# A change to a kernel

A Trainium2 kernel in Tile for eight cores. Each change is traced through the code before it is run; then its result is given, and at the end why.

## The inputs

From the reference program:

~~~python
kernel_name = 'mk_decoder_preln_d1_seqx_r4_f9f6ab'
~~~

The reference program's inputs, by name, type and shape, before any split over the cores:

~~~text
x: bfloat16 [8, 256, 256]
ctx_1024: bfloat16 [8, 256, 256]
L0_attn_Wq: bfloat16 [256, 256]
L0_attn_bq: bfloat16 [256]
L0_attn_Wk: bfloat16 [256, 256]
L0_attn_bk: bfloat16 [256]
L0_attn_Wv: bfloat16 [256, 256]
L0_attn_bv: bfloat16 [256]
L0_attn_Wo: bfloat16 [256, 256]
L0_attn_bo: bfloat16 [256]
L0_xattn_Wq: bfloat16 [256, 256]
L0_xattn_Wk: bfloat16 [256, 256]
L0_xattn_Wv: bfloat16 [256, 256]
L0_xattn_Wfc: bfloat16 [256, 256]
L0_ffn_gamma: bfloat16 [256]
L0_ffn_beta: bfloat16 [256]
L0_ffn_Wg: bfloat16 [8, 256]
L0_ffn_W1: bfloat16 [8, 256, 1024]
L0_ffn_b1: bfloat16 [8, 1024]
L0_ffn_W2: bfloat16 [8, 1024, 256]
L0_ffn_b2: bfloat16 [8, 256]
~~~

## The kernel

This version passes the check below.

~~~python
import numpy as np
import ml_dtypes
from concourse import bass, mybir
from concourse.libnrt import TRN2_NUM_CORES_PER_NODE as NODE
from concourse.libnrt import PhysicalAddress, get_dma_mask_from_physical, logical_to_physical_core_id
from concourse.kernels.custom_comms.operand import DstId, remote_transfer
F32 = mybir.dt.float32
BF = mybir.dt.bfloat16
I32 = mybir.dt.int32
U32 = mybir.dt.uint32
AF = mybir.ActivationFunctionType
OP = mybir.AluOpType
AX = mybir.AxisListType
ET = mybir.EngineType
P = 128
EPS = 1e-5
W = 256
def input_shard_spec():
    ax = ("core_a", "core_b", "hbm")
    return {"x": (ax, None, None), "ctx_1024": (ax, None, None)}
def kernel(tc, ins, outs):
    nc = tc.nc
    with (
        tc.sbuf_pool(name="sb", bufs=1) as sb,
        tc.sbuf_pool(name="rot", bufs=4) as rot,
        tc.psum_pool(name="ps", bufs=6) as ps,
    ):
        body(tc, nc, ins, outs[0], sb, rot, ps)
def body(tc, nc, ins, out, sb, rot, ps):
    V, S, G, T, SY = nc.vector, nc.scalar, nc.gpsimd, nc.tensor, nc.sync
    g = lambda n: ins["L0_" + n]
    cb_ = np.zeros((P, 392), np.float32)
    cb_[:, 0:128] = np.eye(128)
    cb_[:, 128:256] = np.kron(np.eye(8), np.ones((16, 16)))
    cb_[:, 256:264] = np.kron(np.eye(8), np.ones((16, 1)))
    cb_[:, 264:392] = np.triu(np.ones((128, 128)), 1)
    cdram = nc.inline_tensor(cb_.astype(ml_dtypes.bfloat16), name="consts_bf")
    def bank(dt=F32, shape=None):
        return ps.tile(shape or [P, 512], dt, name="bank", tag="bank")
    def ld(eng, name, shape, src, dt=BF):
        t = sb.tile(shape, dt, name=name)
        eng.dma_start(out=t[:], in_=src)
        return t
    nat = lambda ap: ap.rearrange("(t p) d -> p t d", p=P)
    row = lambda ap: ap.rearrange("(o d) -> o d", o=1)
    S.preload_act_table_set("natural_log_exp_and_others")
    pid = nc.partition_id()
    with tc.manual_schedule():
        def ldT(name, src):
            t = sb.tile([P, 2, 256], BF, name=name)
            SY.dma_start_transpose(out=t[:], in_=src)
            return t
        xs = ld(SY, "xs", [P, 2, 256], nat(ins["x"][0, :, :]))
        cst = ld(S, "cst", [P, 392], cdram[:, :])
        ident, ltri = cst[:, 0:128], cst[:, 264:392]
        wk_n = ld(SY, "wk_n", [P, 2, 256], nat(g("attn_Wk")[:, :]))
        wv_n = ld(SY, "wv_n", [P, 2, 256], nat(g("attn_Wv")[:, :]))
        wq_n = ld(SY, "wq_n", [P, 2, 256], nat(g("attn_Wq")[:, :]))
        cx = ld(SY, "cx", [P, 2, 256], nat(ins["ctx_1024"][0, :, :]))
        wkv = sb.tile([P, 2, 2, 256], BF, name="wkv")
        SY.dma_start(out=wkv[:, :, 0, :], in_=nat(g("xattn_Wk")[:, :]))
        SY.dma_start(out=wkv[:, :, 1, :], in_=nat(g("xattn_Wv")[:, :]))
        wo_n = ld(SY, "wo_n", [P, 2, 256], nat(g("attn_Wo")[:, :]))
        woT = ldT("woT", g("attn_Wo")[:, :])
        qm = sb.tile([P, 2, 256], BF, name="qm")
        SY.dma_start(out=qm[:], in_=nat(g("xattn_Wq")[:, :]))
        wfc = sb.tile([P, 2, 272], BF, name="wfc")
        SY.dma_start(out=wfc[:, :, 0:256], in_=nat(g("xattn_Wfc")[:, :]))
        ones = sb.tile([P, 512], BF, name="ones")
        V.memset(ones[:], 1.0)
        brow = sb.tile([P, 4, 256], BF, name="brow")
        V.memset(brow[:], 0.0)
        vin = sb.tile([P, 256], BF, name="vin")
        V.memset(vin[:], 0.0)
        b2n = sb.tile([P, 256], BF, name="b2n")
        V.memset(b2n[:], 0.0)
        b1t = sb.tile([P, 8, P], BF, name="b1t")
        V.memset(b1t[:], 0.0)
        def brow_ld(i, n):
            G.dma_start(out=brow[0:1, i, :], in_=row(g(n)[:]))
        brow_ld(0, "attn_bk")
        brow_ld(2, "attn_bv")
        brow_ld(1, "attn_bq")
        w1 = [sb.tile([P, 2, 1024], BF, name=f"w1_{e}") for e in range(8)]
        w2 = [sb.tile([P, 8, 256], BF, name=f"w2_{e}") for e in range(8)]
        def w2_ld(e, fs):
            SY.dma_start(out=w2[e][:, fs, :], in_=g("ffn_W2")[e, :, :].rearrange("(k p) d -> p k d", p=P)[:, fs, :])
        for e in range(8):
            SY.dma_start(out=w1[e][:], in_=g("ffn_W1")[e, :, :].rearrange("(k p) f -> p k f", p=P))
            if e > 0:
                w2_ld(e - 1, slice(0, 8))
        w2_ld(7, slice(0, 4))
        w2_ld(7, slice(4, 8))
        onef = sb.tile([P, P], F32, name="onef")
        V.memset(onef[:], 1.0)
        ye = [sb.tile([P, 2, W], BF, name=f"ye{i}") for i in range(2)]
        yT = sb.tile([P, 2, 512 + W], BF, name="yT")
        hh = [sb.tile([P, 8, W], BF, name=f"hh{i}") for i in range(2)]
        every = sb.tile([P, 8, 512], BF, name="every")
        fsel = sb.tile([P, 8, W], BF, name="fsel")
        def warm(n):
            pw = bank()
            for _ in range(n):
                T.matmul(pw[:], ones[:, 0:P], ones[:], start=True, stop=True)
        def T2(name, w=256, dt=BF):
            return sb.tile([P, 2, w], dt, name=name)
        mhalf = sb.tile([P, 2], F32, name="mhalf")
        G.memset(mhalf[:], -0.5)
        def cb(name, val):
            t = sb.tile([P, 1], F32, name=name)
            V.memset(t[:], float(val))
            return t[:]
        LN16 = float(0.5 * np.log(65536.0))
        c_eps, c_eps10, c_den = cb("c_eps", EPS), cb("c_eps10", 1e-10 / 1.00001), cb("c_den", 1e-6)
        def rsq(dst, src, bias, tag):
            l = rot.tile(list(src.shape), F32, name="l", tag="rsq" + tag)
            S.activation(l[:], src, AF.Ln, bias=bias)
            S.activation(dst, l[:], AF.Exp, scale=-0.5)
        def transp(src):
            pt = bank(BF, [P, 2, 256])
            for t in range(2):
                for k in range(2):
                    T.transpose(pt[:, k, t * P:(t + 1) * P], src[:, t, k * P:(k + 1) * P], ident)
            return pt
        warm(6)
        mv = sb.tile([P, 2, 2], F32, name="mv")
        rstd = sb.tile([P, 2], F32, name="rstd")
        h, xc = T2("h"), T2("xc")
        hT = sb.tile([P, 2, 2, P], BF, name="hT")
        wkT = T2("wkT")
        sts = []
        for t in range(2):
            st = rot.tile([P, 6], F32, name="st")
            V.bn_stats(st[:], xs[:, t, :])
            sts.append(st)
        for t in range(2):
            V.bn_aggr(mv[:, t, :], sts[t][:])
        rsq(rstd[:], mv[:, :, 1], c_eps, "a")
        brow_ld(3, "attn_bo")
        G.dma_start(out=vin[0:8, :], in_=g("ffn_Wg")[:, :])
        G.dma_start(out=vin[8:9, :], in_=row(g("ffn_gamma")[:]))
        G.dma_start(out=vin[9:10, :], in_=row(g("ffn_beta")[:]))
        G.dma_start(out=b2n[0:8, :], in_=g("ffn_b2")[:, :])
        G.dma_start(out=b1t[0:8, :, :], in_=g("ffn_b1")[:, :].rearrange("e (k f) -> k e f", f=P))
        for t in range(2):
            V.tensor_scalar(xc[:, t, :], xs[:, t, :], mv[:, t, 0:1], None, OP.subtract)
        wqT, wvT, cT = T2("wqT"), T2("wvT"), T2("cT")
        pt = transp(wk_n)
        S.copy(wkT[:], pt[:])
        ptv = transp(wv_n)
        for t in range(2):
            V.tensor_scalar(h[:, t, :], xc[:, t, :], rstd[:, t:t + 1], None, OP.mult)
        for t in range(2):
            ph_ = bank(BF, [P, 2, P])
            for k in range(2):
                T.transpose(ph_[:, k, :], h[:, t, k * P:(k + 1) * P], ident)
            (V.tensor_copy if t == 0 else S.copy)(hT[:, t, :, :], ph_[:])
        S.copy(wvT[:], ptv[:])
        pt = transp(wq_n)
        V.tensor_copy(wqT[:], pt[:])
        small = ps.tile([P, 256], F32, name="small", tag="small", bufs=1)
        iota = sb.tile([P, W], BF, name="iota")
        G.iota(iota[:], pattern=[[1, W]], base=1, channel_multiplier=0, allow_small_or_imprecise_dtypes=True)
        o1 = ones[:, 0:P]
        kr, ke, vs, qr, qe = T2("kr"), T2("ke"), T2("vs"), T2("qr"), T2("qe")
        m_ = sb.tile([P, 256], F32, name="phi_m")
        r_ = sb.tile([P, 256], F32, name="phi_r")
        rq = T2("phi_q", dt=F32)
        pk = []
        for t in range(2):
            pk.append(bank())
            for k in range(2):
                T.matmul(pk[t][:, 0:256], hT[:, t, k, :], wkT[:, k, :], start=(k == 0), stop=False)
            T.matmul(pk[t][:, 0:256], o1, brow[:, 0, :], start=False, stop=True)
        ptc = transp(cx)
        pv = [bank(F32, [P, 256]) for _ in range(2)]
        for t in range(2):
            for k in range(2):
                T.matmul(pv[t][:], hT[:, t, k, :], wvT[:, k, :], start=(k == 0), stop=False)
            T.matmul(pv[t][:], o1, brow[:, 2, :], start=False, stop=True)
        for k in range(2):
            for c in range(2):
                T.matmul(small[:, k:k + 1], wo_n[:, c, k * P:(k + 1) * P], ones[:, 0:1], start=(c == 0), stop=(c == 1))
        pq = [bank(F32, [P, 256]) for _ in range(2)]
        for m in range(2):
            for k in range(2):
                T.matmul(pq[m][:], wqT[:, k, m * P:(m + 1) * P], hT[:, :, k, :], start=(k == 0), stop=False)
            T.matmul(pq[m][:], brow[:, 1, m * P:(m + 1) * P], ones[:, 0:256], start=False, stop=True)
        wom = sb.tile([P, 2], F32, name="wom")
        boc, bocc = sb.tile([P, 2], F32, name="boc"), sb.tile([P, 2], F32, name="bocc")
        cols = sb.tile([P, 2, 10], F32, name="cols")
        V.tensor_scalar(m_[:], pk[0][:, 0:256], 0.0, None, OP.min)
        S.activation(r_[:], pk[1][:, 0:256], AF.Relu, scale=-1.0)
        V.tensor_scalar(kr[:, 0, :], pk[0][:, 0:256], 0.0, None, OP.max)
        S.activation(ke[:, 0, :], m_[:], AF.Exp)
        S.activation(ke[:, 1, :], r_[:], AF.Exp, scale=-1.0)
        V.tensor_scalar(kr[:, 1, :], pk[1][:, 0:256], 0.0, None, OP.max)
        V.tensor_copy(vs[:, 0, :], pv[0][:])
        S.copy(vs[:, 1, :], pv[1][:])
        V.tensor_copy(cT[:], ptc[:])
        for m in range(2):
            S.activation(rq[:, m, :], pq[m][:], AF.Relu, scale=-1.0)
        for m in range(2):
            S.activation(qe[:, m, :], rq[:, m, :], AF.Exp, scale=-1.0)
        V.tensor_scalar(wom[:], small[:, 0:2], 1.0 / 256, None, OP.mult)
        V.tensor_scalar(qr[:, 0, :], pq[0][:], 0.0, None, OP.max)
        S.activation(qr[:, 1, :], pq[1][:], AF.Relu)
        bob = sb.tile([P, 2], BF, name="bob")
        wocT = T2("wocT")
        G.tensor_scalar(wocT[:, 0, :], woT[:, 0, :], wom[:, 0:1], None, OP.subtract)
        kvm, kz = T2("kvm", P), T2("kz", P)
        pz = ps.tile([P, 2, P], F32, name="pz", tag="acc", bufs=1)
        kparts = [(x, t) for t in range(2) for x in (kr, ke)]
        for m in range(2):
            for i, (x, t) in enumerate(kparts):
                T.matmul(small[:, 44 + m:45 + m], x[:, t, m * P:(m + 1) * P], ones[:, 0:1], start=(i == 0), stop=(i == 3))
        zs = sb.tile([P, 2], F32, name="zs")
        V.tensor_copy(zs[:], small[:, 44:46])
        mask = cst[:, 128:256]
        for m in range(2):
            V.tensor_scalar(kz[:, m, :], mask, zs[:, m:m + 1], None, OP.mult)
        for m in range(2):
            mm = slice(m * P, (m + 1) * P)
            for i, (x, t) in enumerate(kparts):
                T.matmul(pz[:, m, :], x[:, t, mm], vs[:, t, mm], start=(i == 0), stop=(i == 3))
        for k in range(2):
            T.matmul(small[:, 16 + k * 10:26 + k * 10], vin[:, k * P:(k + 1) * P], ident[:, 0:10], start=True, stop=True)
            T.matmul(small[:, 36 + k:37 + k], brow[:, 3, k * P:(k + 1) * P], ident[:, 0:1], start=True, stop=True)
        V.tensor_copy(cols[:], small[:, 16:36].rearrange("p (k e) -> p k e", k=2))
        V.tensor_copy(boc[:], small[:, 36:38])
        V.tensor_copy(bob[:], boc[:])
        wfT = T2("wfT")
        ptf = transp(wfc)
        S.copy(wfT[:], ptf[:])
        pd = bank(F32, [P, 2, 256])
        for m in range(2):
            for x in (qe, qr):
                T.matmul(pd[:, m, :], kz[:, m, :], x[:, m, :], start=(x is qe), stop=(x is qr))
        den, rd = T2("den", dt=F32), T2("rd", dt=F32)
        for m in range(2):
            S.activation(den[:, m, :], pd[:, m, :], AF.Ln, bias=c_den)
        for m in range(2):
            S.activation(rd[:, m, :], den[:, m, :], AF.Exp, scale=-1.0)
        for m in range(2):
            V.tensor_tensor(kvm[:, m, :], pz[:, m, :], mask, OP.mult)
        gam = sb.tile([P, 2], F32, name="gam")
        gb = sb.tile([P, 2, 17], F32, name="gb")
        G.memset(gb[:, :, 8:9], -1.0 / 4096)
        G.tensor_scalar(gam[:], cols[:, :, 8], float(1.00001 ** -0.5), None, OP.mult)
        bet = cols[:, :, 9]
        for k in range(2):
            G.tensor_scalar(gb[:, k, 0:8], cols[:, k, 0:8], gam[:, k:k + 1], None, OP.mult)
            G.tensor_scalar(gb[:, k, 9:17], cols[:, k, 0:8], cols[:, k, 9:10], None, OP.mult)
        pc = [bank(), None]
        def ctx_kv(t):
            for k in range(2):
                T.matmul(pc[t][:], cT[:, k, t * P:(t + 1) * P], wkv[:, k, :, :].rearrange("p a b -> p (a b)"), start=(k == 0), stop=(k == 1))
        ctx_kv(0)
        pn = bank(F32, [P, 2, 256])
        for m in range(2):
            for x in (qe, qr):
                T.matmul(pn[:, m, :], kvm[:, m, :], x[:, m, :], start=(x is qe), stop=(x is qr))
        for k in range(2):
            T.matmul(small[:, 40:41], o1, bob[:, k:k + 1], start=(k == 0), stop=(k == 1))
        pc[1] = bank()
        ctx_kv(1)
        nk = sb.tile([P, 2], F32, name="nk")
        nkm = sb.tile([P, 2], F32, name="nkm")
        rk = sb.tile([P, 2], BF, name="rk")
        vvs = [rot.tile([P, 256], F32, name="vv") for _ in range(2)]
        V.tensor_copy(vvs[0][:], pc[0][:, 256:512])
        for t in range(2):
            junk = rot.tile([P, 256], F32, name="junk")
            S.activation(junk[:], pc[t][:, 0:256], AF.Square, accum_out=nk[:, t:t + 1])
        S.copy(vvs[1][:], pc[1][:, 256:512])
        oT, prod = T2("oT"), T2("prod")
        gT = sb.tile([P, 2, 2, 17], BF, name="gT")
        V.tensor_scalar(wocT[:, 1, :], woT[:, 1, :], wom[:, 1:2], None, OP.subtract)
        V.scalar_tensor_tensor(bocc[:], small[:, 40:41].to_broadcast([P, 2]), -1.0 / 256, boc[:], OP.mult, OP.add)
        for m in range(2):
            V.tensor_tensor(oT[:, m, :], pn[:, m, :], rd[:, m, :], OP.mult)
        V.tensor_copy(gT[:, 0, :, :], gb[:])
        V.tensor_tensor(gT[:, 1, :, :], gb[:], gT[:, 0, :, :], OP.subtract)
        xT, xsq = T2("x1cT"), T2("xsq")
        pxs = []
        for c in range(2):
            px = bank()
            for t in range(2):
                T.matmul(px[:, t * P:(t + 1) * P], xc[:, t, c * P:(c + 1) * P], ident, start=(t == 0), stop=False, skip_group_check=True)
            pxs.append(px)
        pa = [ps.tile([P, 256], F32, name="pa", tag="acc", bufs=1), None]
        def y1_part(t):
            T.matmul(pa[t][:], ident, xs[:, t, :], start=True, stop=False, skip_group_check=True)
            T.matmul(pa[t][:], ident, cx[:, t, :], start=False, stop=False, skip_group_check=True)
            T.matmul(pa[t][:], o1, brow[:, 3, :], start=False, stop=False, skip_group_check=True)
        def y1_attn(t):
            for m in range(2):
                T.matmul(pa[t][:], oT[:, m, t * P:(t + 1) * P], woT[:, m, :], start=False, stop=(m == 1), skip_group_check=True)
        for m in range(2):
            for c in range(2):
                T.matmul(pxs[c][:, 0:256], wocT[:, m, c * P:(c + 1) * P], oT[:, m, :], start=False, stop=(m == 1), skip_group_check=True)
        y1_part(0)
        gsb = sb.tile([P, 8], F32, name="gsb")
        cbias = sb.tile([P, 8], F32, name="cbias")
        for j in range(2):
            for k in range(2):
                T.matmul(small[:, 48:65], o1, gT[:, j, k, :], start=(j + k == 0), stop=(j + k == 2))
        for m in range(2):
            for j in range(2):
                for k in range(2):
                    T.matmul(small[:, 66 + m * 9:75 + m * 9], wfT[:, k, m * P:(m + 1) * P], gT[:, j, k, 0:9], start=(j + k == 0), stop=(j + k == 2))
        for k in range(2):
            T.matmul(small[:, 208 + k * 8:216 + k * 8], b2n[:, k * P:(k + 1) * P], ident[:, 0:8], start=True, stop=True)
        for y in ye:
            G.memset(y[:], 0.0)
        G.tensor_scalar(nkm[:], nk[:], 1e-24, None, OP.max)
        G.tensor_tensor(rk[:], nkm[:], mhalf[:], OP.pow)
        V.tensor_scalar(xT[:, 0, :], pxs[0][:, 0:256], bocc[:, 0:1], None, OP.add)
        S.activation(xT[:, 1, :], pxs[1][:, 0:256], AF.Identity, bias=bocc[:, 1:2])
        V.tensor_tensor(prod[:, 0, :], pc[0][:, 0:256], vvs[0][:], OP.mult)
        V.tensor_tensor(prod[:, 1, :], pc[1][:, 0:256], vvs[1][:], OP.mult)
        V.tensor_tensor(xsq[:, 0, :], xT[:, 0, :], xT[:, 0, :], OP.mult)
        S.activation(xsq[:, 1, :], xT[:, 1, :], AF.Square)
        x2 = T2("x2", dt=F32)
        y1 = T2("y1", dt=F32)
        z = T2("z")
        mv2 = sb.tile([P, 2, 2], F32, name="mv2")
        nq = sb.tile([P, 2], F32, name="nq")
        rn = sb.tile([P, 2], F32, name="rn")
        s2 = sb.tile([P, 2], F32, name="s2")
        s3 = sb.tile([P, 2], F32, name="s3")
        lg = T2("lg", 8, F32)
        r0 = T2("r0", 9, F32)
        poq = [bank() for _ in range(2)]
        qsq, qk = T2("qsq"), T2("qk")
        for m in range(2):
            for c in range(2):
                T.matmul(poq[m][:, 0:256], qm[:, c, m * P:(m + 1) * P], xT[:, c, :], start=(c == 0), stop=(c == 1))
        for m in range(2):
            S.activation(qsq[:, m, :], poq[m][:, 0:256], AF.Square)
        for m in range(2):
            for t in range(2):
                T.matmul(pxs[0][:, 260 + m:261 + m], prod[:, t, m * P:(m + 1) * P], rk[:, t:t + 1], start=(t == 0), stop=(t == 1))
        V.tensor_copy(wfc[:, :, 256:265], small[:, 66:84].rearrange("p (m e) -> p m e", m=2))
        V.tensor_scalar(gsb[:], small[:, 48:56], 16.0, None, OP.mult)
        kvc = sb.tile([P, 2], F32, name="kvc")
        V.tensor_copy(kvc[:], pxs[0][:, 260:262])
        for u in range(2):
            for c in range(2):
                T.matmul(pxs[1][:, 256 + u:257 + u], xsq[:, c, u * P:(u + 1) * P], ones[:, 0:1], start=(c == 0), stop=(c == 1))
        ve1 = sb.tile([P, 2], F32, name="ve1")
        V.tensor_copy(cbias[:], small[:, 57:65])
        V.tensor_scalar(ve1[:], pxs[1][:, 256:258], 1.0 / 256, EPS, OP.mult, OP.add)
        V.tensor_scalar(qk[:, 0, :], poq[0][:, 0:256], kvc[:, 0:1], None, OP.mult)
        S.activation(qk[:, 1, :], poq[1][:, 0:256], AF.Copy, scale=kvc[:, 1:2])
        y1_attn(0)
        for u in range(2):
            for m in range(2):
                T.matmul(pxs[0][:, 256 + u:257 + u], qsq[:, m, u * P:(u + 1) * P], ones[:, 0:1], start=(m == 0), stop=(m == 1))
        V.scalar_tensor_tensor(nq[:], ve1[:], 1e-24, pxs[0][:, 256:258], OP.mult, OP.max)
        G.tensor_tensor(rn[:], nq[:], mhalf[:], OP.pow)
        sy0 = sb.tile([P, 1], F32, name="sy0")
        S.activation(y1[:, 0, :], pa[0][:], AF.Identity, accum_out=sy0[:])
        pom = bank(F32, [P, 2, 256])
        pa[1] = bank(F32, [P, 256])
        y1_part(1)
        for t in range(2):
            for m in range(2):
                T.matmul(pom[:, t, :], qk[:, m, t * P:(t + 1) * P], wfc[:, m, 0:256], start=(m == 0), stop=(m == 1))
        prm = poq[1][:, 256:274].rearrange("p (t e) -> p t e", t=2)
        for t in range(2):
            tt = slice(t * P, (t + 1) * P)
            for m in range(2):
                T.matmul(prm[:, t, :], qk[:, m, tt], wfc[:, m, 256:265], start=(m == 0), stop=(m == 1))
        y1_attn(1)
        S.copy(y1[:, 1, :], pa[1][:])
        G.tensor_copy(fsel[:], ident[:, 0:8].unsqueeze(2).to_broadcast([P, 8, W]))
        pr = small[:, 112:130].rearrange("p (t e) -> p t e", t=2)
        for t in range(2):
            tt = slice(t * P, (t + 1) * P)
            for j in range(2):
                for k in range(2):
                    T.matmul(pr[:, t, :], cT[:, k, tt], gT[:, j, k, 0:9], start=(j + k == 0), stop=False)
            for j in range(2):
                for k in range(2):
                    T.matmul(pr[:, t, :], xT[:, k, tt], gT[:, j, k, 0:9], start=False, stop=(j + k == 2))
        warm(9)
        st = rot.tile([P, 6], F32, name="st")
        nm = sb.tile([P, 2], F32, name="nm")
        V.tensor_scalar(nm[:, 1:2], sy0[:], -1.0 / 4096, None, OP.mult)
        V.scalar_tensor_tensor(x2[:, 0, :], pom[:, 0, :], rn[:, 0:1], y1[:, 0, :], OP.mult, OP.add)
        V.scalar_tensor_tensor(nm[:, 0:1], prm[:, 0, 8:9], rn[:, 0:1], nm[:, 1:2], OP.mult, OP.add)
        V.scalar_tensor_tensor(x2[:, 1, :], pom[:, 1, :], rn[:, 1:2], y1[:, 1, :], OP.mult, OP.add)
        junk = rot.tile([P, 256], F32, name="junk")
        S.activation(junk[:], x2[:, 0, :], AF.Square, scale=1.0 / 16, bias=nm[:, 0:1], accum_out=mv2[:, 0, 1:2])
        V.tensor_copy(r0[:], pr)
        V.bn_stats(st[:], x2[:, 1, :])
        V.scalar_tensor_tensor(r0[:, 0, :], prm[:, 0, :], rn[:, 0:1], r0[:, 0, :], OP.mult, OP.add)
        V.bn_aggr(mv2[:, 1, :], st[:])
        rsq(s2[:], mv2[:, :, 1], c_eps10, "b")
        V.scalar_tensor_tensor(r0[:, 1, :], prm[:, 1, :], rn[:, 1:2], r0[:, 1, :], OP.mult, OP.add)
        for t in range(2):
            V.scalar_tensor_tensor(r0[:, t, 0:8], gsb[:], r0[:, t, 8:9], r0[:, t, 0:8], OP.mult, OP.add)
        mx = T2("mx", 8, F32)
        ix = T2("ix", 8, U32)
        io8 = sb.tile([P, 8], F32, name="io8")
        V.tensor_scalar(io8[:], iota[:, 0:8], -1.0, None, OP.add)
        for t in range(2):
            V.scalar_tensor_tensor(lg[:, t, :], r0[:, t, 0:8], s2[:, t:t + 1], cbias[:], OP.mult, OP.add)
        nmn, nms = sb.tile([P, 2], F32, name="nmn"), sb.tile([P, 2], F32, name="nms")
        G.tensor_scalar(nmn[:, 0:1], nm[:, 0:1], 16.0, None, OP.mult)
        G.tensor_scalar(nmn[:, 1:2], mv2[:, 1, 0:1], -1.0, None, OP.mult)
        G.tensor_tensor(nms[:], nmn[:], s2[:], OP.mult)
        S.activation(z[:, 0, :], x2[:, 0, :], AF.Identity, scale=s2[:, 0:1], bias=nms[:, 0:1])
        S.preload_act_table_set("gelu_apprx_tanh_and_others")
        G.tensor_scalar(z[:, 1, :], x2[:, 1, :], s2[:, 1:2], nms[:, 1:2], OP.mult, OP.add)
        a3 = sb.tile([P, 2], F32, name="a3")
        c3 = sb.tile([P, 2], F32, name="c3")
        G.tensor_scalar(a3[:], mv2[:, :, 1], EPS, None, OP.add)
        G.tensor_tensor(s3[:], a3[:], mhalf[:], OP.pow)
        G.tensor_scalar(a3[:], s3[:], 1.0, None, OP.add)
        G.tensor_tensor(c3[:], s3[:], nmn[:], OP.mult)
        for t in range(2):
            V.max(mx[:, t, :], lg[:, t, :])
        for t in range(2):
            V.max_index(ix[:, t, :], mx[:, t, :], lg[:, t, :])
        io8b = io8[:].unsqueeze(1).unsqueeze(1).to_broadcast([P, 2, 2, 8])
        oh = sb.tile([P, 2, 2, 8], BF, name="oh")
        V.tensor_tensor(oh[:], io8b, ix[:, :, 0:2].rearrange("p t j -> p j t").unsqueeze(3).to_broadcast([P, 2, 2, 8]), OP.is_equal)
        cs = T2("cs", 24)
        sel = cs[:, :, 16:24]
        V.tensor_tensor(sel, oh[:, 0, :, :], oh[:, 1, :, :], OP.add)
        pp = small[:, 160:208]
        pcnt = bank()
        for j in range(2):
            for t in range(2):
                T.matmul(pcnt[:, 0:8], ones[:, 0:P], oh[:, j, t, :], start=(j + t == 0), stop=(j + t == 2))
        for j in range(2):
            T.matmul(pp[:, 0:16], ltri, oh[:, j, :, :].rearrange("p t e -> p (t e)"), start=(j == 0), stop=False)
        for j in range(2):
            T.matmul(pp[:, 8:16], ones[:, 0:P], oh[:, j, 0, :], start=False, stop=(j == 1))
        pos = T2("pos", 8, F32)
        ci = sb.tile([1, 8], I32, name="ci")
        ci2 = sb.tile([1, 8], I32, name="ci2")
        V.tensor_scalar(ci[0:1, 0:8], pcnt[0:1, 0:8], 1.0, None, OP.max)
        V.scalar_tensor_tensor(pos[:], pp[:, 0:16].rearrange("p (t e) -> p t e", t=2), 1.0, sel, OP.add, OP.mult)
        warm(3)
        WHY = "sums of 0/1 selections of this core's 256 tokens"
        engs = {"pe": (T, ET.PE), "act": (S, ET.Activation), "dve": (V, ET.DVE)}
        r1, r2 = {}, {}
        def load_counts(key):
            eng, et = engs[key]
            k1, kw, k2 = eng.to_reg(1), eng.to_reg(W), eng.to_reg(2)
            _, cnt = nc.values_load_multi_w_load_instructions(ci[0:1, :], engines=[et], min_val=1, max_val=256, skip_runtime_bounds_check_because=WHY)
            for e in range(8):
                r1[key, e], r2[key, e] = eng.shape_register(e), eng.shape_register(8 + e)
            u = [(k1, k1)] * 3
            def move(*es):
                eng.move_shape(
                    [r[key, e] for e in es for r in (r1, r2)],
                    [s for e in es for s in ([(k1, cnt[e])] + u, [(k1, cnt[e]), (kw, k2)] + u[:2])],
                )
            def rest():
                for e in (1, 3, 5):
                    move(e, e + 1)
                move(7)
            move(0)
            return rest
        def d1(ap, key, e):
            return ap.shape_from_register(r1[key, e])
        def d2(ap, key, e):
            return ap.shape_from_register(r2[key, e])
        acc = [None, None]
        def onehot(e, eng):
            pm_ = rot.tile([P, 2, W], BF, name="pm", bufs=8)
            for t in range(2):
                eng.tensor_scalar(pm_[:, t, :], iota[:], pos[:, t, e:e + 1], None, OP.is_equal)
            return pm_
        def gather_mm(e, pm_):
            px = [bank(F32, [P, W]) for _ in range(2)]
            for k in range(2):
                for t in range(2):
                    T.matmul(d1(px[k][:], "pe", e), z[:, t, k * P:(k + 1) * P], d1(pm_[:, t, :], "pe", e), start=(t == 0), stop=(t == 1))
            return px
        def gather_ev(e, px):
            xg = rot.tile([P, 2, W], BF, name="xg", bufs=2)
            V.tensor_scalar(d1(xg[:, 0, :], "dve", e), d1(px[0][:], "dve", e), gam[:, 0:1], bet[:, 0:1], OP.mult, OP.add)
            S.activation(d1(xg[:, 1, :], "act", e), d1(px[1][:], "act", e), AF.Identity, scale=gam[:, 1:2], bias=bet[:, 1:2])
            return xg
        def l1(e, xg, b):
            ph = bank(F32, [P, 2, W])
            T.matmul(d2(ph[:], "pe", e), b1t[:, e, :], d2(fsel[:, 2 * b:2 * b + 2, :], "pe", e), start=True, stop=False, skip_group_check=True)
            for j in range(2):
                f = 2 * b + j
                for k in range(2):
                    T.matmul(d1(ph[:, j, :], "pe", e), w1[e][:, k, f * P:(f + 1) * P], d1(xg[:, k, :], "pe", e), start=False, stop=(k == 1), skip_group_check=True)
            S.activation(d2(hh[e % 2][:, 2 * b:2 * b + 2, :], "act", e), d2(ph[:], "act", e), AF.Gelu_apprx_tanh)
        def l2(e, py, d):
            for f in range(8):
                T.matmul(d1(py[d], "pe", e), w2[e][:, f, d * P:(d + 1) * P], d1(hh[e % 2][:, f, :], "pe", e), start=(f == 0), stop=(f == 7))
        def y_ev(e, py, d):
            if (e, d) == (6, 1):
                V.tensor_scalar(d1(ye[0][:, 1, :], "dve", 6), d1(py[1], "dve", 6), b2c[:, 1, 6:7], None, OP.add)
            else:
                S.activation(d1(ye[e % 2][:, d, :], "act", e), d1(py[d], "act", e), AF.Identity, bias=b2c[:, d, e:e + 1])
        def place(e):
            V.tensor_copy(yT[:, :, bass.ds(off[e], W)], ye[e % 2][:])
        ys = sb.tile([P, 4, 256], BF, name="ys")
        GT = sb.tile([P, 4, 2, P], BF, name="GT")
        ex = T2("ex", 8, F32)
        ssum = sb.tile([P, 2], F32, name="ssum")
        dn = sb.tile([P, 2], F32, name="dn")
        gt = sb.tile([P, 2, 2], F32, name="gt")
        posc = sb.tile([P, 2, 2, 2], F32, name="posc")
        pw = [T2(f"pw{i}", W) for i in range(2)]
        res0, res1 = sb.tile([P, 256], F32, name="res0"), sb.tile([P, 256], BF, name="res1")
        b2c = T2("b2c", 8, F32)
        def prefix():
            for t in range(2):
                V.tensor_tensor_scan(cs[:, t, 0:7], ones[:, 0:7], cs[:, t, 15:22], 0.0, OP.mult, OP.add)
        th = T2("th", 8, F32)
        def softmax_a():
            V.tensor_tensor(th[:], mx[:], mx[:, :, 0:1].to_broadcast([P, 2, 8]), OP.subtract)
        def softmax_b():
            V.tensor_scalar(ex[:], th[:], -1.0, 1.0, OP.mult, OP.add)
            V.reciprocal(ex[:], ex[:])
            V.scalar_tensor_tensor(ex[:], th[:], 1.0, ex[:], OP.add, OP.mult)
            V.tensor_reduce(ssum[:], ex[:], AX.X, OP.add)
        def gates_a():
            offs = sb.tile([P, 8], F32, name="offs")
            pq2 = T2("pq2", 8, F32)
            pr2 = sb.tile([P, 2, 2, 8], F32, name="pr2")
            V.scalar_tensor_tensor(dn[:], ssum[:], 1e-9, ex[:, :, 1], OP.mult, OP.add)
            V.tensor_copy(offs[:], pp[:, 24:32])
            V.tensor_scalar(dn[:], dn[:], 1.0, None, OP.add)
            V.tensor_tensor(pq2[:], pos[:], offs[:].unsqueeze(1).to_broadcast([P, 2, 8]), OP.add)
            V.reciprocal(gt[:, 0, :], dn[:])
            for j in range(2):
                V.tensor_tensor(pr2[:, j, :, :], pq2[:], oh[:, j, :, :], OP.mult)
            V.tensor_tensor(gt[:, 1, :], gt[:, 0, :], ex[:, :, 1], OP.mult)
            V.tensor_reduce(posc[:, 0, :, :], pr2[:], AX.X, OP.add)
            V.tensor_scalar(posc[:, 1, :, :], posc[:, 0, :, :], -256.0, None, OP.add)
        def scat(i, t):
            if True:
                tmp = rot.tile([P, 2, W], BF, name="ptmp", bufs=4)
                for j in range(2):
                    V.tensor_scalar(tmp[:, j, :], iota[:], posc[:, i, j, t:t + 1], gt[:, j, t:t + 1], OP.is_equal, OP.mult)
                G.tensor_tensor(pw[i][:, t, :], tmp[:, 0, :], tmp[:, 1, :], OP.add)
        def scat_t(i):
            pt = bank(BF, [P, 2, 2, P])
            for j in range(2):
                for t in range(2):
                    T.transpose(pt[:, j, t, :], pw[i][:, t, j * P:(j + 1) * P], ident)
            S.copy(GT[:, 2 * i:2 * i + 2, :, :], pt[:])
        def accum(t, j, src, start=False, stop=False):
            T.matmul(acc[t][:], GT[:, j, t, :], src, start=start, stop=stop, skip_group_check=True)
        V.memset(cs[:, :, 7:8], 0.0)
        V.tensor_copy(cs[:, :, 15:16], cs[:, :, 23:24])
        pm = [None] * 8
        pm[0] = onehot(0, V)
        rest = load_counts("pe")
        px = gather_mm(0, pm[0])
        warm(1)
        rest()
        rest = load_counts("dve")
        rest_a = load_counts("act")
        xg = gather_ev(0, px)
        rest()
        rest_a()
        pm[1] = onehot(1, V)
        pm[2] = onehot(2, V)
        for e in range(4, 8):
            pm[e] = onehot(e, G)
        G.memset(every[:, 0, 0:16], 0.0)
        for e in range(8):
            l1(e, xg, 0)
            l1(e, xg, 1)
            if e < 7:
                px = gather_mm(e + 1, pm[e + 1])
                xgn = gather_ev(e + 1, px)
            if e == 0:
                V.tensor_copy(b2c[:], small[:, 208:224].rearrange("p (k e) -> p k e", k=2))
                prefix()
                softmax_a()
            if e == 1:
                S.activation(th[:], th[:], AF.Tanh, scale=0.5)
                pm[3] = onehot(3, V)
            if e == 2:
                softmax_b()
            if e == 3:
                gates_a()
            if e in (4, 5):
                for t in range(2):
                    scat(e - 4, t)
            if e == 5:
                for t in range(2):
                    G.tensor_scalar((res0, res1)[t][:], x2[:, t, :], a3[:, t:t + 1], c3[:, t:t + 1], OP.mult, OP.add)
            if e == 6:
                scat_t(0)
            if e > 0:
                if e < 7:
                    py2 = bank(F32, [P, 2, W])
                    py = [py2[:, d, :] for d in range(2)]
                else:
                    py = [bank(F32, [P, W])[:] for _ in range(2)]
                l2(e - 1, py, 0)
            if e < 7:
                l1(e, xg, 2)
            if e == 1:
                for t in range(2):
                    T.matmul(pp[:, 24:32], ones[:, 0:P], cs[:, t, 0:8], start=(t == 0), stop=(t == 1))
                V.tensor_copy(ci2[0:1, :], pp[0:1, 24:32])
                _, off = nc.values_load_multi_w_load_instructions(ci2[0:1, :], engines=[ET.DVE], min_val=0, max_val=512, skip_runtime_bounds_check_because=WHY)
            if e > 0:
                l2(e - 1, py, 1)
                for d in range(2):
                    y_ev(e - 1, py, d)
                place(e - 1)
            if e == 7:
                l1(e, xg, 2)
            l1(e, xg, 3)
            if e == 6:
                scat_t(1)
            xg = xgn
        for t in range(2):
            acc[t] = ps.tile([P, 256], F32, name="acc", tag=("acc", "small")[t], bufs=1)
        fin = T2("fin")
        def back(pt, j, d):
            T.transpose(pt[:, d * P:(d + 1) * P], yT[:, d, j * P:(j + 1) * P], ident)
        pb = bank(BF, [P, 2, 256])
        py7 = [bank(F32, [P, W]) for _ in range(2)]
        for fs in (range(4), range(4, 8)):
            for d in range(2):
                for f in fs:
                    T.matmul(d1(py7[d][:], "pe", 7), w2[7][:, f, d * P:(d + 1) * P], d1(hh[1][:, f, :], "pe", 7), start=(f == 0), stop=(f == 7))
        for j in range(2):
            for d in range(2):
                back(pb[:, j, :], 2 + j, d)
        T.matmul(acc[1][:], ident, res1[:], start=True, stop=False, skip_group_check=True)
        S.activation(d1(yT[:, 0, 0:W], "act", 7), d1(py7[0][:], "act", 7), AF.Identity, bias=b2c[:, 0, 7:8])
        V.tensor_scalar(d1(yT[:, 1, 0:W], "dve", 7), d1(py7[1][:], "dve", 7), b2c[:, 1, 7:8], None, OP.add)
        pbs = [bank(BF, [P, 256]) for _ in range(2)]
        for d in range(2):
            for j in range(2):
                back(pbs[j], j, d)
        S.copy(ys[:, 2, :], pb[:, 0, :])
        V.tensor_copy(ys[:, 3, :], pb[:, 1, :])
        for t in range(2):
            for j in (2, 3):
                accum(t, j, ys[:, j, :], start=(t == 0 and j == 2))
        S.copy(ys[:, 0, :], pbs[0][:])
        V.tensor_copy(ys[:, 1, :], pbs[1][:])
        for t in range(2):
            for j in range(2):
                accum(t, j, ys[:, j, :], stop=(j == 1))
            if t == 0:
                V.tensor_tensor(fin[:, 0, :], acc[0][:], res0[:], OP.add)
            else:
                S.copy(fin[:, 1, :], acc[1][:])
    with tc.collective(replica_groups=[list(range(8))], shared_outs=[every[:]], sems=7) as cc:
        send_to_rank0(tc, cc, every, fin)
    store = lambda eng, b, src: eng.dma_start(out=out[b, :, :].rearrange("(t p) d -> p t d", p=P), in_=src)
    with tc.If(pid == 0):
        store(SY, 0, fin[:])
        for b in (1, 2, 3, 7, 4, 5, 6):
            store(SY if b in (1, 3, 4, 6) else S, b, every[:, b, :].rearrange("p (t d) -> p t d", t=2))
def send_to_rank0(tc, cc, every, fin):
    phys = lambda lg, slot: logical_to_physical_core_id(lg, slot, trn_type="TRN2")
    alike = all(phys(k, 0) == phys(k, 1) for k in range(NODE))
    for arm in tc.SwitchCoreId([ET.Pool], n=NODE if alike else 4 * NODE):
        slot = 0 if alike else arm.node_id_4 & 1
        lg = arm.logical % NODE
        rank = lg % 8
        first = lg - rank
        mask = lambda r: get_dma_mask_from_physical(phys(first + r, slot), phys(first, slot))
        if rank == 0:
            cc.wait_entry_barrier(synchronizes=[every[:]])
            for r in range(1, 8):
                cc.wait_inc(cc.sems[r - 1], bin(mask(r)).count("1"), acquire=[every[:, r, :]])
        else:
            to = PhysicalAddress.from_phys(phys(first, slot))
            cc.remote_dma_fused([
                remote_transfer(
                    dst_ids=[DstId(rid=to.rid, pnc=to.pnc)],
                    dma_engine_mask=mask(rank),
                    remote_sem=cc.sems[rank - 1].sem,
                    src=fin[:].rearrange("p t d -> p (t d)"),
                    dst=every[:, rank, :],
                )
            ])
~~~

## The check

Each version is built for the chip and then run in the instruction-level simulator with its race detector on. The run must end, and the outputs must be finite and agree with the reference within bounds. A version can fail by a data race, a semaphore race, a deadlock, NaN or inf, wrong values, a read of memory that it has not written, or a refusal by the build. The simulator fills memory that was never written with NaN and refuses most reads of bytes that still belong to an earlier tile. Tile gives a tile its slot at its first write; tiles of one tag take their slots in the order in which the code first writes them, while other ready work may be reordered; a deadlock over slots is found when the kernel is built.

## Change 1, to the kernel above

~~~diff
--- before.py
+++ after.py
@@ -499,8 +499,8 @@
             for f in range(8):
                 T.matmul(d1(py[d], "pe", e), w2[e][:, f, d * P:(d + 1) * P], d1(hh[e % 2][:, f, :], "pe", e), start=(f == 0), stop=(f == 7))
         def y_ev(e, py, d):
-            if (e, d) == (6, 1):
-                V.tensor_scalar(d1(ye[0][:, 1, :], "dve", 6), d1(py[1], "dve", 6), b2c[:, 1, 6:7], None, OP.add)
+            if e == 6:
+                V.tensor_scalar(yT[:, d, bass.ds(off[6], W)], py[d], b2c[:, d, 6:7], None, OP.add)
             else:
                 S.activation(d1(ye[e % 2][:, d, :], "act", e), d1(py[d], "act", e), AF.Identity, bias=b2c[:, d, e:e + 1])
         def place(e):
@@ -551,7 +551,7 @@
             for j in range(2):
                 for t in range(2):
                     T.transpose(pt[:, j, t, :], pw[i][:, t, j * P:(j + 1) * P], ident)
-            S.copy(GT[:, 2 * i:2 * i + 2, :, :], pt[:])
+            (S.copy if i == 0 else V.tensor_copy)(GT[:, 2 * i:2 * i + 2, :, :], pt[:])
         def accum(t, j, src, start=False, stop=False):
             T.matmul(acc[t][:], GT[:, j, t, :], src, start=start, stop=stop, skip_group_check=True)
         V.memset(cs[:, :, 7:8], 0.0)
@@ -575,6 +575,9 @@
         for e in range(8):
             l1(e, xg, 0)
             l1(e, xg, 1)
+            if e == 7:
+                l1(e, xg, 2)
+                l1(e, xg, 3)
             if e < 7:
                 px = gather_mm(e + 1, pm[e + 1])
                 xgn = gather_ev(e + 1, px)
@@ -615,10 +618,10 @@
                 l2(e - 1, py, 1)
                 for d in range(2):
                     y_ev(e - 1, py, d)
-                place(e - 1)
-            if e == 7:
-                l1(e, xg, 2)
-            l1(e, xg, 3)
+                if e < 7:
+                    place(e - 1)
+            if e < 7:
+                l1(e, xg, 3)
             if e == 6:
                 scat_t(1)
             xg = xgn
@@ -627,15 +630,15 @@
         fin = T2("fin")
         def back(pt, j, d):
             T.transpose(pt[:, d * P:(d + 1) * P], yT[:, d, j * P:(j + 1) * P], ident)
-        pb = bank(BF, [P, 2, 256])
+        pb = [bank(BF, [P, 256]) for _ in range(2)]
         py7 = [bank(F32, [P, W]) for _ in range(2)]
         for fs in (range(4), range(4, 8)):
             for d in range(2):
                 for f in fs:
                     T.matmul(d1(py7[d][:], "pe", 7), w2[7][:, f, d * P:(d + 1) * P], d1(hh[1][:, f, :], "pe", 7), start=(f == 0), stop=(f == 7))
-        for j in range(2):
-            for d in range(2):
-                back(pb[:, j, :], 2 + j, d)
+        for d in range(2):
+            for j in range(2):
+                back(pb[j], 2 + j, d)
         T.matmul(acc[1][:], ident, res1[:], start=True, stop=False, skip_group_check=True)
         S.activation(d1(yT[:, 0, 0:W], "act", 7), d1(py7[0][:], "act", 7), AF.Identity, bias=b2c[:, 0, 7:8])
         V.tensor_scalar(d1(yT[:, 1, 0:W], "dve", 7), d1(py7[1][:], "dve", 7), b2c[:, 1, 7:8], None, OP.add)
@@ -643,16 +646,16 @@
         for d in range(2):
             for j in range(2):
                 back(pbs[j], j, d)
-        S.copy(ys[:, 2, :], pb[:, 0, :])
-        V.tensor_copy(ys[:, 3, :], pb[:, 1, :])
-        for t in range(2):
-            for j in (2, 3):
-                accum(t, j, ys[:, j, :], start=(t == 0 and j == 2))
+        S.copy(ys[:, 2, :], pb[0][:])
+        V.tensor_copy(ys[:, 3, :], pb[1][:])
+        for t in range(2):
+            for j in (3, 2):
+                accum(t, j, ys[:, j, :], start=(t == 0 and j == 3))
         S.copy(ys[:, 0, :], pbs[0][:])
         V.tensor_copy(ys[:, 1, :], pbs[1][:])
         for t in range(2):
-            for j in range(2):
-                accum(t, j, ys[:, j, :], stop=(j == 1))
+            for j in (1, 0):
+                accum(t, j, ys[:, j, :], stop=(j == 0))
             if t == 0:
                 V.tensor_tensor(fin[:, 0, :], acc[0][:], res0[:], OP.add)
             else:
~~~

### Trace

1. The hunks, in order.
   - `y_ev`: for `e == 6`, both halves now go by VectorE from `py[d]` straight into `yT[:, d, bass.ds(off[6], W)]`. The input has no shape register. `ye[0]` is no longer used for expert 6.
   - `scat_t`: copy 1 into `GT[:, 2:4]` moves from ScalarE to VectorE.
   - Loop top: for `e == 7`, `l1` blocks 2 and 3 run before `l2(6, ...)`, touching `hh[1]`, tag `bank` and `xg`.
   - Loop bottom: `place(6)` is dropped, and `l1(e, xg, 3)` there runs only for `e < 7`.
   - Tail: `pb` becomes two `[P, 256]` BF tiles of tag `bank`, with the transposes in d-outer order.
   - `ys[:, 2]` and `ys[:, 3]` read the two tiles. The `accum` order becomes 3, 2, then 1, 0, with start and stop moved to match.

2. `y_ev`, legality. `V.tensor_scalar(yT[:, d, bass.ds(off[6], W)], py[d], b2c[:, d, 6:7], None, OP.add)` has one PSUM fp32 tensor input, an fp32 `[P, 1]` SBUF scalar and a bf16 SBUF output. The Trainium skill (PSUM) lets VectorE read PSUM and allows at most one tensor input from it, so the operands are legal. `off` was loaded with `engines=[ET.DVE]`, and `place` already uses it on VectorE for a dynamic destination. Shapes agree: `[128, 256]` on both sides.

3. Is the destination range right? `prefix` scans `cs[:, t, 15:22]`. Column 15 was set from column 23, which is expert 7, and 16 to 21 are experts 0 to 5. Hence off[0] = n7, off[1] = n7 + n0, and off[6] = n7 + n0 + ... + n5.
   - With 256 tokens and two picks each, the total is 512, so off[6] + n6 = 512.
   - The write covers off[6] to off[6] + 255, at most 767, and `yT` has `512 + W` = 768 columns. It is in bounds.
   - Columns past n6 land at 512 and above. `back` reads `j * P` to `(j + 1) * P` for j up to 3, that is 0 to 511, so the surplus columns never reach an output.

4. Order of the writes into `yT`. `place(5)` runs at e = 6 and writes its surplus over expert 6's range. The new write is traced later on the same engine to the same tile, so the tracked write-after-write order holds. Expert 7's write to `yT[:, d, 0:W]` is limited to n7 columns by `d1(..., 7)` and is traced afterwards. No wrong value arises here.

5. What does the new instruction read? At e = 7, `py = [bank(F32, [P, W])[:] for _ in range(2)]`. Its only writer is `l2(6, py, d)`: `T.matmul(d1(py[d], "pe", 6), ...)`. `d1` takes the shape from register `r1["pe", 6]`, which `move` sets to `(k1, cnt[6])`. So the matmuls for f = 0 to 7 write columns 0 to cnt[6] - 1 of each tile and no others.
   - The count comes from `pcnt`, clamped below at 1 and at most 256. The mean over eight experts is 512 / 8 = 64. With cnt[6] = 64, columns 0 to 63 are written and 64 to 255 are not.
   - The removed line read `d1(py[1], "dve", 6)`, 64 columns. Its sibling on ScalarE read `d1(py[d], "act", e)`, also 64.
   - The new line reads `py[d]`, all 256 columns.

6. Does any other line fill columns 64 to 255? No memset touches `py`, and `start=(f == 0)` clears only the written-bits of the bank. The Trainium skill (PSUM) says bits are cleared and bytes not written by the matmul keep their old data. The `G.memset(y[:], 0.0)` loop covers `ye`, in SBUF. It made the full-width read in `place` safe, and it does nothing for PSUM.

7. Whose bytes are they? Tag `bank` has six slots reused through the whole kernel. Before `py` at e = 7 the slots held, among others, `pw`, `pk`, `pv`, `pq`, `poq`, `px`, `ph`, `py2` and the `pt` of `scat_t`. The bytes in columns 64 to 255 were last written by such a tile, under another tile's ownership, or possibly by none. The check states that most reads of bytes still belonging to an earlier tile are refused and that memory never written is filled with NaN. Both cases break at this instruction, and only cnt[6] = 256 would spare it: every token would have to choose expert 6. That the surplus is harmless downstream (step 3) does not change the read itself.

8. Do other dynamic PSUM reads run full width? `gather_ev` reads `d1(px[..])`, `l1` reads `d2(ph[:])`, and the expert 7 tail reads `d1(py7[..])`. All match their writers' widths. The changed line is alone in exceeding its writer.

9. `l1(7, xg, 2)` and `l1(7, xg, 3)` moved up. They write `hh[1][:, 4:8]`, last read by `l2(5, ...)` at e = 6, which is traced earlier. `xg` for 7 was made at e = 6 as `xgn`. Each `ph` is released by its Gelu, which does not wait on anything later in tag `bank`. Nothing waits in a circle.

10. Tail slots. First writes in tag order are `py7[0]`, `py7[1]`, `pb[0]`, `pb[1]`, `pbs[0]`, `pbs[1]`: six tiles for six slots. The creation order, with `pb` before `py7`, does not matter, since slots go at the first write. Earlier tiles are released by readers that need none of these. `acc` and `small` have a slot each, giving eight banks in total.

11. Transposes into `pb[j]`: `back(pb[j], 2 + j, d)` fills columns d * 128 onward for d = 0 and 1, so all 256 columns are written before the copies. They read `yT` columns 256 to 511, apart from the 0 to 255 range written next.

12. `accum` order. For t = 0, j = 3 comes first with start true, and the later ones accumulate up to j = 0 with stop. For t = 1 the start is the `res1` identity matmul. The sums are the same four terms. `GT` by `V.tensor_copy` is a full-width bf16 read of a fully transposed tile, so it is sound.

13. Weighing. Slots, order, offsets and arithmetic hold. One fault is left: the 256-column read of `py[d]` for expert 6, of which only cnt[6] columns belong to that tile. It occurs on every schedule at e = 7, before any output. The forecast is a refusal for reading PSUM bytes this tile never wrote. That a slot had never been filled there is less likely after so many full-width tiles.

Verdict before the run: it reads memory that it has not written, or goes out of bounds (chance of passing: 17 in 100).

### Result

The version read memory that it had not written, or went out of bounds.

~~~text
concourse.bass_interp.WorkerFailure: Worker process crashed during simulation: 1 (exit code 1), 2 (exit code 1), 3 (exit code 1), 4 (exit code 1), 5 (exit code 1), 6 (exit code 1), 7 (exit code 1), 8 (exit code 1)
Worker 1 raised RuntimeError: Attempt to read data for psum tensor bank_1228 (id: 88) accessed memory that's potentially conflicting with
- bank_470 (line 39, id: 24)
- bank_922 (line 39, id: 53)
~~~

## Trying a fix

Steps 5 and 7 hold the fault: `bank_1228` is likely one of expert 6's two `py` tiles, read by the new `V.tensor_scalar` at all 256 columns. `bank_470` and `bank_922` likely own the bytes past `cnt[6]`. A full-width first write supplies them and keeps the direct evacuation.

~~~diff
--- before.py
+++ after.py
@@ -607,4 +607,6 @@
                 else:
                     py = [bank(F32, [P, W])[:] for _ in range(2)]
+                    for d in range(2):
+                        V.memset(py[d], 0.0)
                 l2(e - 1, py, 0)
             if e < 7:
~~~

Each `py` tile is zeroed over 256 columns before `l2(6, py, d)`, whose start matmul overwrites only its own columns, so the surplus reads as zero plus bias and lands at column 512 or later. The bank count stays the same. The memset becomes the first write, still after every `ph` of expert 7, and waits only on earlier readers. The remaining risk is a fault in the tail that the refused read hid. Chance of passing: 86 in 100.

The patched version passed the check.

The run confirms that a full-width first write of `py[d]` clears the refusal, and shows no second fault; the patched version was not run on a chip. The patch gives the read bytes that its own tile has written and keeps the direct write into `yT`. The columns that it zeroes for the surplus never reach an output, so by the code it only quiets the check. `l2(6, ...)` now waits for two VectorE memsets, queued behind `place(5)`. The other place to mend is `y_ev`, with register shapes on both operands. The cause named the tiles as likely, a guess that the pass supports.

## Why change 1 failed

The rule is the check's own: most reads of bytes that still belong to an earlier tile are refused, even where the values are never used. Before the change, each evacuation of an expert's PSUM tile took its width from the same count as the matmuls, and the full-width read in `place` was of `ye` in SBUF, zeroed by `G.memset(y[:], 0.0)`.

On a chip the stale columns land at 512 and above in `yT`, which `back` never reads, and VectorE keeps partitions and columns separate. By the code, only the checker objects; not run on a chip.

The trace in hindsight. Step 5 decided it, with steps 6 and 7. The offsets in step 3 recount correctly: off[6] + n6 = 512 (`cnt[6]` is n6 with a floor of 1), last column at most 767 of 768.

Step 5's mean of 64 follows from 256 tokens with two picks each over eight experts; the mismatch of widths does not rest on it, since any `cnt[6]` below 256 is enough.

The result settles step 13's doubt between an earlier tile's bytes and a slot never filled there: earlier owners were found. The patched version keeps the direct write into `yT` of steps 2 to 4, and the moved `l1` calls, the split `pb` and the `accum` order of steps 9 to 12.

To carry over. When an evacuation of a PSUM tile written through a shape register is rewritten, compare the read's width with the matmuls' register width; a zeroed SBUF staging tile may be what made a later full-width copy legal.
